# A change to a kernel

A Trainium2 kernel in raw Bass. Each change is traced through the code before it is run; then its result is given, and at the end why.

## The inputs

The reference program's inputs, by name, type and shape:

~~~text
x: float32 [64, 64, 1024]
cond_128: float32 [64, 128]
fside_S_0: float32 [64]
L0_cond_weight: float32 [64, 16, 9]
L0_cond_c_weight: float32 [64, 128]
L0_ffn_kernel: float32 [1024, 1024]
L0_ffn_bias: float32 [1024]
~~~

## The kernel

This version passes the check below.

~~~python
from contextlib import ExitStack
import concourse.bass as bass
from concourse import mybir
ALU = mybir.AluOpType
ACT = mybir.ActivationFunctionType
F32 = mybir.dt.float32
F32R = mybir.dt.float32r
BF16 = mybir.dt.bfloat16
I16 = mybir.dt.int16
AX_X = mybir.AxisListType.X
P = 128
N, C, L = 64, 64, 1024
GROUPS, TAPS, C_DIM = 4, 9, 128
CG = C // GROUPS
Q = P // CG
BLOCKS = L // Q
WIN = BLOCKS + 1
PAD = TAPS // 2
NS = P // CG
TILES = N // NS * GROUPS
F = 1024
HALF = 512
NH = HALF // BLOCKS
JH = HALF // P
TINY = 2.0 ** -126
LAG = (2, 4)
TAIL = LAG[1] + 1
XWIN, XSPLIT, LEVELS, YRING, ORING, RSRING = 4, 3, 6, 5, 4, 8
KB = F // P
K_INT = 4
ACT_K = (1, 3, 5, 7)
def build(nc, xw, xr, wt, cond_t, cw_t, cond_bias, ker, bias, out):
    with ExitStack() as ctx:
        def sb(name, shape, dt):
            return ctx.enter_context(nc.sbuf_tensor(name, shape, dt))
        def ps(name, shape, dt=F32):
            return ctx.enter_context(nc.psum_tensor(name, shape, dt))
        def sem(name):
            return ctx.enter_context(nc.semaphore(name))
        ident = sb("ident", [P, P], F32)
        ident_b = sb("ident_b", [P, P], BF16)
        ones = sb("ones", [P, P], F32)
        mask = sb("mask", [P, NS], F32)
        same = sb("same", [P, CG], F32)
        same_b = sb("same_b", [P, Q, CG], F32)
        warm = sb("warm", [P, 2], F32)
        select = sb("select", [P, N], F32R)
        w_raw = sb("w_raw", [P, 2, Q, GROUPS, CG], F32)
        w_hi = sb("w_hi", [P, 2, GROUPS, Q, CG], F32R)
        w_lo = sb("w_lo", [P, 2, GROUPS, Q, CG], F32R)
        condt = sb("condt", [C_DIM, N], F32)
        cond2 = sb("cond2", [C_DIM, 2, N], F32)
        cwt = sb("cwt", [C_DIM, C], F32)
        cbias = sb("cbias", [1, C], F32)
        ctx_r = sb("ctx_r", [P, C], F32R)
        ctx2 = sb("ctx2", [P, GROUPS, Q, CG], F32R)
        k_raw = sb("k_raw", [P, KB, Q * P], F32)
        k_max = sb("k_max", [P, KB], F32)
        k_scale = sb("k_scale", [P, KB], F32)
        k_inv = sb("k_inv", [P, KB], F32)
        k_int = sb("k_int", [P, K_INT, Q * P], I16)
        k_scale_b = sb("k_scale_b", [P, F], F32)
        kq = sb("kq", [P, Q, F], BF16)
        b_row = sb("b_row", [P, F], F32)
        b_stat = sb("b_stat", [P, 4], F32)
        b_int = sb("b_int", [P, F], I16)
        bq = sb("bq", [P, F], F32)
        xwin = sb("xwin", [P, XWIN, NS * WIN], F32)
        x_hi = sb("x_hi", [P, XSPLIT, NS, WIN], F32R)
        x_lo = sb("x_lo", [P, XSPLIT, NS, WIN], F32R)
        col_max = sb("col_max", [P, 2, NS, Q], F32)
        scale8 = sb("scale8", [P, 2, NS], F32)
        inv8 = sb("inv8", [P, 2, NS], F32)
        picked = sb("picked", [P, 2, NS], F32)
        row_scale = sb("row_scale", [P, RSRING], F32)
        a_int = sb("a_int", [P, 2, NS * BLOCKS], I16)
        a_t = sb("a_t", [P, LEVELS, Q, NS, CG], BF16)
        y = sb("y", [P, YRING, F], F32)
        y_max = sb("y_max", [P, 2], F32)
        y_scale = sb("y_scale", [P, 2], F32)
        y_inv = sb("y_inv", [P, 2], F32)
        y_int = sb("y_int", [P, 2, F], I16)
        o_sb = sb("o_sb", [P, ORING, F], F32)
        conv_ps = ps("conv_ps", [P, 2, 2, HALF])
        dense_ps = ps("dense_ps", [P, 2, HALF])
        small_ps = ps("small_ps", [P, HALF])
        spread_ps = small_ps[:, 0:NS * Q]
        cmax_ps = small_ps[:, NS * Q:NS * Q + NS]
        rmax_ps = small_ps[:, NS * Q + NS:NS * Q + 2 * NS]
        turn_ps = ps("turn_ps", [P, NS, P], I16)
        s = {name: sem(name) for name in (
            "cond_in", "b_in", "ones_made", "ident_made", "ident_b_made", "warm_made",
            "mask_made", "same_made", "same_b_made", "select_made", "cond_made", "ctx_mm",
            "ctx_rounded", "ctx_made", "w_hi_made", "w_lo_made",
            "k_max_made", "k_scale_made", "k_inv_made", "k_rounded_dve", "k_rounded_act",
            "k_turned", "k_taken", "b_max_made", "b_scale_made", "b_inv_made",
            "b_rounded", "b_made",
            "hi_made", "lo_made", "conv_made", "col_max_made", "col_max_masked",
            "max_spread", "row_max_made", "scale_made", "picked_made", "inv_made", "a_rounded", "a_turned",
            "a_made", "dense_made0", "dense_made1", "scaled0", "scaled1", "biased0", "biased1",
            "y_max_made", "y_scale_made", "y_inv_made", "y_rounded", "y_dequantised")}
        w_in = [sem(f"w_in{i}") for i in range(2)]
        xwin_in = [sem(f"xwin_in{i}") for i in range(XWIN)]
        k_in = [sem(f"k_in{i}") for i in range(KB // 2)]
        summed = [sem(f"summed{i}") for i in range(ORING)]
        stored = [sem(f"stored{i}") for i in range(ORING)]
        block = ctx.enter_context(nc.Block())
        def wait(eng, name, value):
            if value > 0:
                eng.wait_ge(s[name] if isinstance(name, str) else name, value)
        def there(t):
            return 0 <= t < TILES
        def half(h):
            return slice(h * HALF, (h + 1) * HALF)
        def nth(t, ring):
            return 16 * (t // ring + 1)
        def k_bank(user):
            return dense_ps[:, user % 2, :]
        K_USERS = (0, 1, 2, 3, "scale0", 4, 5, 6, 7, "scale1")
        def k_taken_of(what):
            return K_USERS.index(what) + 1 if what in K_USERS else 0
        @block.sync
        def _(sp):
            def load_k(pair):
                sp.dma_start(k_raw[:, 2 * pair:2 * pair + 2, :],
                             ker[2 * pair:2 * pair + 2].rearrange("f p d -> p f d")
                             ).then_inc(k_in[pair], 16)
            def load_xwin(t):
                wait(sp, "lo_made", t - XWIN + 1)
                sp.dma_start(xwin[:, t % XWIN, :], xw[t]).then_inc(xwin_in[t % XWIN], 16)
            for ch in range(2):
                sp.dma_start(w_raw[:, ch].rearrange("p q g o -> p (q g o)"), wt[ch]
                             ).then_inc(w_in[ch], 16)
            load_xwin(0)
            load_k(0)
            load_k(1)
            load_xwin(1)
            load_k(2)
            load_k(3)
            load_xwin(2)
            sp.dma_start(b_row[:], bias.partition_broadcast(P)).then_inc(s["b_in"], 16)
            load_xwin(3)
            for k in range(1, TILES + TAIL + 1):
                if XWIN <= k + XWIN - 1 < TILES:
                    load_xwin(k + XWIN - 1)
                t = k - TAIL
                if there(t):
                    at = t % ORING
                    sp.wait_ge(summed[at], nth(t, ORING))
                    sp.dma_start(out[t], o_sb[:, at, :]).then_inc(stored[at], 16)
            for at in range(ORING):
                sp.wait_ge(stored[at], 16 * (TILES // ORING))
        @block.gpsimd
        def _(pool):
            pool.memset(ones[:], 1.0).then_inc(s["ones_made"], 1)
            pool.wait_ge(s["ones_made"], 1)
            pool.affine_select(out=ident[:], in_=ones[:], compare_op=ALU.is_equal, fill=0.0,
                               base=0, pattern=[[-1, P]], channel_multiplier=1
                               ).then_inc(s["ident_made"], 1)
            def split_w(ch):
                pool.wait_ge(s["w_hi_made"], ch + 1)
                pool.tensor_tensor(w_lo[:, ch], w_raw[:, ch].rearrange("p q g o -> p g q o"),
                                   w_hi[:, ch].bitcast(F32), ALU.subtract
                                   ).then_inc(s["w_lo_made"], 1)
            def split(t):
                wait(pool, "hi_made", t + 1)
                wait(pool, "conv_made", t - XSPLIT + 1)
                at = t % XSPLIT
                pool.tensor_tensor(x_lo[:, at].rearrange("p n b -> p (n b)"),
                                   xwin[:, t % XWIN, :],
                                   x_hi[:, at].bitcast(F32).rearrange("p n b -> p (n b)"),
                                   ALU.subtract).then_inc(s["lo_made"], 1)
            def add_bias(t, h):
                wait(pool, "b_made", 1)
                wait(pool, f"scaled{h}", t + 1)
                at = t % YRING
                pool.tensor_tensor(y[:, at, half(h)], y[:, at, half(h)], bq[:, half(h)],
                                   ALU.add).then_inc(s[f"biased{h}"], 1)
            def add_x(t):
                wait(pool, "y_dequantised", t + 1)
                at = t % ORING
                pool.dma_start(o_sb[:, at, :], xr[t], accum_op=ALU.add).then_inc(summed[at], 16)
            for ch in range(2):
                split_w(ch)
            for t in range(2):
                split(t)
            for k in range(TILES + TAIL + 1):
                if there(k + 2):
                    split(k + 2)
                for h in range(2):
                    if there(k - LAG[h]):
                        add_bias(k - LAG[h], h)
                if there(k - TAIL):
                    add_x(k - TAIL)
        @block.scalar
        def _(act):
            act.dma_start(condt[:], cond_t).then_inc(s["cond_in"], 16)
            act.dma_start(cwt[:], cw_t).then_inc(s["cond_in"], 16)
            act.dma_start(cbias[:], cond_bias.unsqueeze(0)).then_inc(s["cond_in"], 16)
            act.wait_ge(s["ones_made"], 1)
            act.activation(warm[:], ones[:, 0:2], ACT.Copy, scale=ones[:, 2:3]
                           ).then_inc(s["warm_made"], 1)
            act.wait_ge(s["ident_made"], 1)
            act.copy(ident_b[:], ident[:]).then_inc(s["ident_b_made"], 1)
            for part in range(2):
                rows = slice(part * N, (part + 1) * N)
                act.copy(select[rows, :], ident[rows, rows]).then_inc(s["select_made"], 1)
            act.wait_ge(s["cond_in"], 48)
            act.copy(cond2[:], condt[:].unsqueeze(1).to_broadcast([C_DIM, 2, N])
                     ).then_inc(s["cond_made"], 1)
            for ch in range(2):
                act.wait_ge(w_in[ch], 16)
                act.copy(w_hi[:, ch], w_raw[:, ch].rearrange("p q g o -> p g q o")
                         ).then_inc(s["w_hi_made"], 1)
            def round_x(t):
                wait(act, xwin_in[t % XWIN], nth(t, XWIN))
                wait(act, "conv_made", t - XSPLIT + 1)
                wait(act, "lo_made", t - XSPLIT + 1)
                act.copy(x_hi[:, t % XSPLIT].rearrange("p n b -> p (n b)"),
                         xwin[:, t % XWIN, :]).then_inc(s["hi_made"], 1)
            def k_round(fb):
                act.wait_ge(s["k_inv_made"], fb // 2 + 1)
                wait(act, "k_taken", k_taken_of(fb - K_INT))
                act.activation(k_int[:, fb % K_INT], k_raw[:, fb, :], ACT.Copy,
                               scale=k_inv[:, fb:fb + 1]).then_inc(s["k_rounded_act"], 1)
            def k_take(user):
                act.wait_ge(s["k_turned"], user + 1)
                what = K_USERS[user]
                if what in ("scale0", "scale1"):
                    ins = act.copy(k_scale_b[:, half(int(what[-1]))], k_bank(user))
                else:
                    ins = act.copy(kq[:, :, what * P:(what + 1) * P],
                                   k_bank(user).bitcast(I16).rearrange("b (q f) -> b q f", q=Q))
                ins.then_inc(s["k_taken"], 1)
            def bias_levels():
                act.wait_ge(s["b_inv_made"], 1)
                act.activation(b_int[:], b_row[:], ACT.Copy, scale=b_stat[:, 2:3]
                               ).then_inc(s["b_rounded"], 1)
                act.wait_ge(s["b_rounded"], 1)
                act.activation(bq[:], b_int[:], ACT.Copy, scale=b_stat[:, 1:2]
                               ).then_inc(s["b_made"], 1)
            def take_levels(t):
                wait(act, "a_turned", t + 1)
                wait(act, "dense_made0", t - LEVELS + 1)
                wait(act, "dense_made1", t - LEVELS + 1)
                act.copy(a_t[:, t % LEVELS].rearrange("b q j o -> b j q o"),
                         turn_ps[:].rearrange("b j (q o) -> b j q o", q=Q)
                         ).then_inc(s["a_made"], 1)
            def quantise(t):
                at, o_at = t % 2, t % ORING
                wait(act, "y_inv_made", t + 1)
                wait(act, "y_dequantised", t - 1)
                act.activation(y_int[:, at], y[:, t % YRING, :], ACT.Copy,
                               scale=y_inv[:, at:at + 1]).then_inc(s["y_rounded"], 1)
                if t >= ORING:
                    act.wait_ge(stored[o_at], nth(t - ORING, ORING))
                wait(act, "y_rounded", t + 1)
                act.activation(o_sb[:, o_at, :], y_int[:, at], ACT.Copy,
                               scale=y_scale[:, at:at + 1]).then_inc(s["y_dequantised"], 1)
            round_x(0)
            k_round(1)
            k_take(0)
            k_take(1)
            round_x(1)
            k_round(3)
            k_take(2)
            k_take(3)
            k_take(4)
            for k in range(TILES + TAIL):
                if there(k - 1):
                    take_levels(k - 1)
                if there(k + 2):
                    round_x(k + 2)
                if k < 2:
                    k_round(5 + 2 * k)
                    k_take(5 + 2 * k)
                    k_take(6 + 2 * k)
                if k == 2:
                    k_take(9)
                if k == 2:
                    bias_levels()
                if there(k - TAIL):
                    quantise(k - TAIL)
        @block.tensor
        def _(pe):
            pe.wait_ge(s["cond_made"], 1)
            pe.matmul(small_ps[:, 0:C], cond2[:].rearrange("d p n -> d (p n)"), cwt[:],
                      start=True, stop=False)
            pe.matmul(small_ps[:, 0:C], ones[0:1, :], cbias[:], start=False, stop=True
                      ).then_inc(s["ctx_mm"], 1)
            def conv(t):
                at, g, n0 = t % 2, t % GROUPS, t // GROUPS * NS
                x_at = t % XSPLIT
                wait(pe, "a_rounded", t - 1)
                wait(pe, "hi_made", t + 1)
                for hs in range(2):
                    ns = slice(n0 + hs * NH, n0 + (hs + 1) * NH)
                    mm = pe.matmul(
                        conv_ps[:, at, hs, :].rearrange("p (n b) -> p n b", n=NH),
                        ctx2[:, g].rearrange("k q o -> k (q o)"),
                        select[:, ns].unsqueeze(2).to_broadcast([P, NH, BLOCKS]),
                        start=True, stop=False, skip_group_check=True)
                for x, w in ((x_hi, w_hi), (x_hi, w_lo), (x_lo, w_hi)):
                    if x is x_lo:
                        wait(pe, "lo_made", t + 1)
                    for ch in range(2):
                        for hs in range(2):
                            mm = pe.matmul(
                                conv_ps[:, at, hs, :].rearrange("p (n b) -> p n b", n=NH),
                                w[:, ch, g].rearrange("p q o -> p (q o)"),
                                x[:, x_at, hs * NH:(hs + 1) * NH, ch:ch + BLOCKS],
                                start=False, stop=False, skip_group_check=True)
                mm.then_inc(s["conv_made"], 1)
            def spread_max(t):
                wait(pe, "col_max_masked", t + 1)
                if t == 0:
                    pe.wait_ge(s["same_b_made"], 1)
                pe.matmul(spread_ps, same_b[:].rearrange("p q o -> p (q o)"),
                          col_max[:, t % 2].rearrange("p n q -> p (n q)"),
                          start=True, stop=True).then_inc(s["max_spread"], 1)
            def turn_levels(t):
                wait(pe, "a_rounded", t + 1)
                wait(pe, "a_made", t)
                for j in range(NS):
                    mm = pe.transpose(turn_ps[:, j, :].bitcast(BF16),
                                      a_int[:, t % 2, j * BLOCKS:(j + 1) * BLOCKS].bitcast(BF16),
                                      ident_b[:])
                mm.then_inc(s["a_turned"], 1)
            def dense(t, h):
                wait(pe, "a_made", t + 1)
                wait(pe, f"scaled{h}", t)
                if t == 0:
                    pe.wait_ge(s["k_taken"], len(K_USERS) - 1 + h)
                for q in range(Q):
                    mm = pe.matmul(dense_ps[:, h, :],
                                   a_t[:, t % LEVELS, q].rearrange("b j o -> b (j o)"),
                                   kq[:, q, half(h)], start=(q == 0), stop=(q == Q - 1))
                mm.then_inc(s[f"dense_made{h}"], 1)
            def k_turn(user):
                wait(pe, "k_taken", user - 1)
                what = K_USERS[user]
                if what in ("scale0", "scale1"):
                    h = int(what[-1])
                    pe.wait_ge(s["k_inv_made"], 2 * (h + 1))
                    for j in range(JH):
                        f = h * JH + j
                        mm = pe.matmul(k_bank(user)[:, j * P:(j + 1) * P],
                                       k_scale[:, f:f + 1].to_broadcast([P, P]), ident[:],
                                       start=True, stop=True)
                else:
                    if what in ACT_K:
                        pe.wait_ge(s["k_rounded_act"], ACT_K.index(what) + 1)
                    else:
                        pe.wait_ge(s["k_rounded_dve"], what // 2 + 1)
                    for q in range(Q):
                        mm = pe.transpose(
                            k_bank(user).bitcast(BF16)[:, q * P:(q + 1) * P],
                            k_int[:, what % K_INT, q * P:(q + 1) * P].bitcast(BF16), ident_b[:])
                mm.then_inc(s["k_turned"], 1)
            pe.wait_ge(s["ident_b_made"], 1)
            pe.wait_ge(s["w_lo_made"], 2)
            pe.wait_ge(s["select_made"], 2)
            pe.wait_ge(s["ctx_made"], 2)
            for k in range(TILES + LAG[1]):
                if there(k):
                    conv(k)
                if k == 0:
                    for user in range(4):
                        k_turn(user)
                if k == 1:
                    for user in range(4, 7):
                        k_turn(user)
                if there(k - 1):
                    turn_levels(k - 1)
                if k == 2:
                    k_turn(9)
                if there(k - LAG[0]):
                    dense(k - LAG[0], 0)
                if there(k):
                    spread_max(k)
                if k == 1:
                    for user in range(7, 9):
                        k_turn(user)
                if there(k - LAG[1]):
                    dense(k - LAG[1], 1)
        @block.vector
        def _(dve):
            dve.wait_ge(s["ident_made"], 1)
            dve.tensor_reduce(mask[:], ident[:].rearrange("p (q o) -> p q o", q=Q), AX_X, ALU.add
                              ).then_inc(s["mask_made"], 1)
            dve.tensor_reduce(same[:], ident[:].rearrange("p (q o) -> p o q", q=Q), AX_X, ALU.add
                              ).then_inc(s["same_made"], 1)
            dve.wait_ge(s["same_made"], 1)
            dve.tensor_copy(same_b[:], same[:].unsqueeze(1).to_broadcast([P, Q, CG])
                            ).then_inc(s["same_b_made"], 1)
            dve.wait_ge(s["ctx_mm"], 1)
            dve.tensor_copy(ctx_r[:], small_ps[:, 0:C]).then_inc(s["ctx_rounded"], 1)
            dve.wait_ge(s["ctx_rounded"], 1)
            dve.tensor_copy(ctx2[0:N], ctx_r[0:N].bitcast(F32).rearrange("k (g o) -> k g o", g=GROUPS)
                            .unsqueeze(2).to_broadcast([N, GROUPS, Q, CG])
                            ).then_inc(s["ctx_made"], 1)
            dve.tensor_tensor(
                ctx2[N:P],
                small_ps[N:P, 0:C].rearrange("k (g o) -> k g o", g=GROUPS)
                .unsqueeze(2).to_broadcast([N, GROUPS, Q, CG]),
                ctx_r[N:P].bitcast(F32).rearrange("k (g o) -> k g o", g=GROUPS)
                .unsqueeze(2).to_broadcast([N, GROUPS, Q, CG]), ALU.subtract
                ).then_inc(s["ctx_made"], 1)
            def k_levels(pair):
                fs = slice(2 * pair, 2 * pair + 2)
                dve.wait_ge(k_in[pair], 16)
                dve.tensor_reduce(k_max[:, fs], k_raw[:, fs, :], AX_X, ALU.max,
                                  apply_absolute_value=True).then_inc(s["k_max_made"], 1)
                dve.wait_ge(s["k_max_made"], pair + 1)
                dve.tensor_scalar(k_scale[:, fs], k_max[:, fs], 1.0 / 127, TINY, ALU.mult,
                                  ALU.max).then_inc(s["k_scale_made"], 1)
                dve.wait_ge(s["k_scale_made"], pair + 1)
                dve.reciprocal(k_inv[:, fs], k_scale[:, fs]).then_inc(s["k_inv_made"], 1)
                dve.wait_ge(s["k_inv_made"], pair + 1)
                fb = 2 * pair
                wait(dve, "k_taken", k_taken_of(fb - K_INT))
                dve.tensor_scalar(k_int[:, fb % K_INT], k_raw[:, fb, :], k_inv[:, fb:fb + 1], None,
                                  ALU.mult).then_inc(s["k_rounded_dve"], 1)
            def bias_scale():
                dve.wait_ge(s["b_in"], 16)
                dve.tensor_reduce(b_stat[:, 0:1], b_row[:], AX_X, ALU.max,
                                  apply_absolute_value=True).then_inc(s["b_max_made"], 1)
                dve.wait_ge(s["b_max_made"], 1)
                dve.tensor_scalar(b_stat[:, 1:2], b_stat[:, 0:1], 1.0 / 32767, TINY, ALU.mult,
                                  ALU.max).then_inc(s["b_scale_made"], 1)
                dve.wait_ge(s["b_scale_made"], 1)
                dve.reciprocal(b_stat[:, 2:3], b_stat[:, 1:2]).then_inc(s["b_inv_made"], 1)
            def scale_half(t, h):
                wait(dve, f"dense_made{h}", t + 1)
                wait(dve, "y_rounded", t - YRING + 1)
                dve.scalar_tensor_tensor(out=y[:, t % YRING, half(h)], in0=dense_ps[:, h, :],
                                         scalar=row_scale[:, t % RSRING:t % RSRING + 1],
                                         in1=k_scale_b[:, half(h)],
                                         op0=ALU.mult, op1=ALU.mult).then_inc(s[f"scaled{h}"], 1)
            def column_max(t):
                wait(dve, "conv_made", t + 1)
                dve.tensor_reduce(cmax_ps,
                                  conv_ps[:, t % 2].rearrange("p h (n b) -> p (h n) b", b=BLOCKS),
                                  AX_X, ALU.max, apply_absolute_value=True
                                  ).then_inc(s["col_max_made"], 1)
                wait(dve, "col_max_made", t + 1)
                wait(dve, "max_spread", t - 1)
                if t == 0:
                    dve.wait_ge(s["mask_made"], 1)
                dve.tensor_tensor(col_max[:, t % 2], cmax_ps.unsqueeze(2).to_broadcast([P, NS, Q]),
                                  mask[:].unsqueeze(1).to_broadcast([P, NS, Q]), ALU.mult
                                  ).then_inc(s["col_max_masked"], 1)
            def levels(t):
                at, r_at = t % 2, t % RSRING
                wait(dve, "max_spread", t + 1)
                dve.tensor_reduce(rmax_ps, spread_ps.rearrange("p (n q) -> p n q", q=Q),
                                  AX_X, ALU.max).then_inc(s["row_max_made"], 1)
                wait(dve, "row_max_made", t + 1)
                dve.tensor_scalar(scale8[:, at], rmax_ps, 1.0 / 127, TINY, ALU.mult,
                                  ALU.max).then_inc(s["scale_made"], 1)
                wait(dve, "scaled1", t - RSRING + 1)
                dve.tensor_tensor_reduce(out=picked[:, at], in0=rmax_ps, in1=mask[:],
                                         scale=1.0 / 127, scalar=0.0, op0=ALU.mult, op1=ALU.add,
                                         accum_out=row_scale[:, r_at:r_at + 1]
                                         ).then_inc(s["picked_made"], 1)
                wait(dve, "scale_made", t + 1)
                dve.reciprocal(inv8[:, at], scale8[:, at]).then_inc(s["inv_made"], 1)
                wait(dve, "inv_made", t + 1)
                wait(dve, "a_turned", t - 1)
                dve.tensor_tensor(a_int[:, at].rearrange("p (n b) -> p n b", b=BLOCKS),
                                  conv_ps[:, at].rearrange("p h (n b) -> p (h n) b", b=BLOCKS),
                                  inv8[:, at].unsqueeze(2).to_broadcast([P, NS, BLOCKS]), ALU.mult
                                  ).then_inc(s["a_rounded"], 1)
            def out_scale(t):
                at = slice(t % 2, t % 2 + 1)
                wait(dve, "biased0", t + 1)
                wait(dve, "biased1", t + 1)
                dve.tensor_reduce(y_max[:, at], y[:, t % YRING, :], AX_X, ALU.max,
                                  apply_absolute_value=True).then_inc(s["y_max_made"], 1)
                wait(dve, "y_max_made", t + 1)
                wait(dve, "y_dequantised", t - 1)
                dve.tensor_scalar(y_scale[:, at], y_max[:, at], 1.0 / 127, TINY, ALU.mult,
                                  ALU.max).then_inc(s["y_scale_made"], 1)
                wait(dve, "y_scale_made", t + 1)
                dve.reciprocal(y_inv[:, at], y_scale[:, at]).then_inc(s["y_inv_made"], 1)
            k_levels(0)
            k_levels(1)
            for k in range(TILES + TAIL):
                if there(k):
                    column_max(k)
                if k < 2:
                    k_levels(2 + k)
                if there(k - TAIL):
                    out_scale(k - TAIL)
                if there(k - LAG[0]):
                    scale_half(k - LAG[0], 0)
                if there(k):
                    levels(k)
                if there(k - LAG[1]):
                    scale_half(k - LAG[1], 1)
                if k == 1:
                    bias_scale()
def kernel(x, cond_128, fside_S_0, L0_cond_weight, L0_cond_c_weight, L0_ffn_kernel, L0_ffn_bias):
    import numpy as np
    import concourse.bacc as bacc
    from concourse.bass_utils import run_bass_kernel_spmd
    x = np.asarray(x).reshape(N // NS, NS, GROUPS, CG, L)
    padded = np.pad(x, ((0, 0),) * 4 + ((PAD, PAD),))
    windows = padded.reshape(N // NS, NS, GROUPS, CG, WIN, Q)[..., ::-1].transpose(0, 2, 5, 3, 1, 4)
    taps = np.asarray(L0_cond_weight).reshape(GROUPS, CG, CG, TAPS)[..., ::-1].transpose(2, 3, 0, 1)
    taps = np.pad(taps.reshape(CG, TAPS, C), ((0, 0), (Q - 1, Q - 1), (0, 0)))
    toeplitz = np.stack([np.stack([taps[:, Q * (1 - ch) + u:Q * (1 - ch) + u + Q]
                                   for u in range(Q)]) for ch in range(2)])
    turned = np.asarray(L0_ffn_kernel).reshape(P, Q, KB, P).transpose(2, 3, 1, 0)
    arrays = {
        "x_windows": windows.reshape(TILES, P, NS * WIN),
        "x_rows": x.transpose(0, 2, 1, 3, 4).reshape(TILES, P, L),
        "taps": toeplitz.reshape(2, P, Q * C),
        "cond_t": np.asarray(cond_128).T,
        "c_weight_t": np.asarray(L0_cond_c_weight).T,
        "cond_bias": np.asarray(fside_S_0),
        "ffn_kernel": turned.reshape(KB, P, Q * P),
        "ffn_bias": np.asarray(L0_ffn_bias),
    }
    arrays = {k: np.ascontiguousarray(v) for k, v in arrays.items()}
    nc = bacc.Bacc("TRN2", target_bir_lowering=False, num_devices=1)
    args = [nc.dram_tensor(k, v.shape, mybir.dt.from_np(v.dtype), kind="ExternalInput").ap()
            for k, v in arrays.items()]
    out = nc.dram_tensor("out", (TILES, P, F), F32, kind="ExternalOutput").ap()
    build(nc, *args, out)
    got = run_bass_kernel_spmd(nc, [arrays], core_ids=[0]).results[0]["out"]
    return np.ascontiguousarray(got.reshape(N // NS, GROUPS, NS, CG, F).transpose(0, 2, 1, 3, 4)
                                ).reshape(N, C, F)
~~~

## The check

Each version is built for the chip and then run in the instruction-level simulator with its race detector on. The run must end, and the outputs must be finite and agree with the reference within bounds. A version can fail by a data race, a semaphore race, a deadlock, NaN or inf, wrong values, a read of memory that it has not written, or a refusal by the build. The simulator fills memory that was never written with NaN and refuses most reads of bytes that still belong to an earlier tile.

## Change 1, to the kernel above

~~~diff
--- before.py
+++ after.py
@@ -25,10 +25,13 @@
 TINY = 2.0 ** -126
 LAG = (2, 4)
 TAIL = LAG[1] + 1
-XWIN, XSPLIT, LEVELS, YRING, ORING, RSRING = 4, 3, 6, 5, 4, 8
+XWIN, XSPLIT, LEVELS, YRING, ORING, RSRING = 4, 3, 6, 5, 5, 8
 KB = F // P
 K_INT = 4
-ACT_K = (1, 3, 5, 7)
+ACT_K = (1, 3)
+DVE_K = (0, 2, 4, 5, 6, 7)
+WARM = 2
+LAST = TILES - 1
 def build(nc, xw, xr, wt, cond_t, cw_t, cond_bias, ker, bias, out):
     with ExitStack() as ctx:
         def sb(name, shape, dt):
@@ -98,12 +101,14 @@
             "hi_made", "lo_made", "conv_made", "col_max_made", "col_max_masked",
             "max_spread", "row_max_made", "scale_made", "picked_made", "inv_made", "a_rounded", "a_turned",
             "a_made", "dense_made0", "dense_made1", "scaled0", "scaled1", "biased0", "biased1",
-            "y_max_made", "y_scale_made", "y_inv_made", "y_rounded", "y_dequantised")}
+            "y_max_made", "y_scale_made", "y_inv_made", "y_rounded", "y_dequantised", "o_made", "last_rounded", "last_made")}
         w_in = [sem(f"w_in{i}") for i in range(2)]
         xwin_in = [sem(f"xwin_in{i}") for i in range(XWIN)]
         k_in = [sem(f"k_in{i}") for i in range(KB // 2)]
-        summed = [sem(f"summed{i}") for i in range(ORING)]
+        x_in = [sem(f"x_in{i}") for i in range(ORING)]
         stored = [sem(f"stored{i}") for i in range(ORING)]
+        def conv_cols(at):
+            return conv_ps[:, at].rearrange("p h (n b) -> p (h n) b", b=BLOCKS)
         block = ctx.enter_context(nc.Block())
         def wait(eng, name, value):
             if value > 0:
@@ -115,7 +120,7 @@
         def nth(t, ring):
             return 16 * (t // ring + 1)
         def k_bank(user):
-            return dense_ps[:, user % 2, :]
+            return dense_ps[:, user % 2 if user < 5 else 1, :]
         K_USERS = (0, 1, 2, 3, "scale0", 4, 5, 6, 7, "scale1")
         def k_taken_of(what):
             return K_USERS.index(what) + 1 if what in K_USERS else 0
@@ -140,16 +145,30 @@
             load_xwin(2)
             sp.dma_start(b_row[:], bias.partition_broadcast(P)).then_inc(s["b_in"], 16)
             load_xwin(3)
+            def load_x(t):
+                at = t % ORING
+                if t >= ORING:
+                    sp.wait_ge(stored[at], nth(t - ORING, ORING))
+                sp.dma_start(o_sb[:, at, :], xr[t]).then_inc(x_in[at], 16)
+            def store(t):
+                sp.wait_ge(s["o_made"], t + 1)
+                sp.dma_start(out[t], o_sb[:, t % ORING, :]).then_inc(stored[t % ORING], 16)
+            def store_last():
+                for h in range(2):
+                    sp.wait_ge(s["last_made"], h + 1)
+                    sp.dma_start(out[LAST][:, half(h)], o_sb[:, LAST % ORING, half(h)]
+                                 ).then_inc(stored[LAST % ORING], 16)
             for k in range(1, TILES + TAIL + 1):
                 if XWIN <= k + XWIN - 1 < TILES:
                     load_xwin(k + XWIN - 1)
-                t = k - TAIL
-                if there(t):
-                    at = t % ORING
-                    sp.wait_ge(summed[at], nth(t, ORING))
-                    sp.dma_start(out[t], o_sb[:, at, :]).then_inc(stored[at], 16)
+                if there(k - TAIL + 2):
+                    load_x(k - TAIL + 2)
+                if 0 <= k - TAIL - 1 < LAST:
+                    store(k - TAIL - 1)
+            store_last()
             for at in range(ORING):
-                sp.wait_ge(stored[at], 16 * (TILES // ORING))
+                sp.wait_ge(stored[at], nth(LAST - (LAST - at) % ORING, ORING)
+                           + 16 * (at == LAST % ORING))
         @block.gpsimd
         def _(pool):
             pool.memset(ones[:], 1.0).then_inc(s["ones_made"], 1)
@@ -170,27 +189,20 @@
                                    xwin[:, t % XWIN, :],
                                    x_hi[:, at].bitcast(F32).rearrange("p n b -> p (n b)"),
                                    ALU.subtract).then_inc(s["lo_made"], 1)
-            def add_bias(t, h):
-                wait(pool, "b_made", 1)
-                wait(pool, f"scaled{h}", t + 1)
-                at = t % YRING
-                pool.tensor_tensor(y[:, at, half(h)], y[:, at, half(h)], bq[:, half(h)],
-                                   ALU.add).then_inc(s[f"biased{h}"], 1)
             def add_x(t):
+                at = t % ORING
                 wait(pool, "y_dequantised", t + 1)
-                at = t % ORING
-                pool.dma_start(o_sb[:, at, :], xr[t], accum_op=ALU.add).then_inc(summed[at], 16)
+                pool.wait_ge(x_in[at], nth(t, ORING))
+                pool.tensor_tensor(o_sb[:, at, :], y[:, t % YRING, :], o_sb[:, at, :], ALU.add
+                                   ).then_inc(s["o_made"], 1)
             for ch in range(2):
                 split_w(ch)
             for t in range(2):
                 split(t)
-            for k in range(TILES + TAIL + 1):
+            for k in range(TILES + TAIL):
                 if there(k + 2):
                     split(k + 2)
-                for h in range(2):
-                    if there(k - LAG[h]):
-                        add_bias(k - LAG[h], h)
-                if there(k - TAIL):
+                if 0 <= k - TAIL < LAST:
                     add_x(k - TAIL)
         @block.scalar
         def _(act):
@@ -220,7 +232,6 @@
                          xwin[:, t % XWIN, :]).then_inc(s["hi_made"], 1)
             def k_round(fb):
                 act.wait_ge(s["k_inv_made"], fb // 2 + 1)
-                wait(act, "k_taken", k_taken_of(fb - K_INT))
                 act.activation(k_int[:, fb % K_INT], k_raw[:, fb, :], ACT.Copy,
                                scale=k_inv[:, fb:fb + 1]).then_inc(s["k_rounded_act"], 1)
             def k_take(user):
@@ -246,48 +257,79 @@
                 act.copy(a_t[:, t % LEVELS].rearrange("b q j o -> b j q o"),
                          turn_ps[:].rearrange("b j (q o) -> b j q o", q=Q)
                          ).then_inc(s["a_made"], 1)
+            def round_levels(t):
+                at = t % 2
+                wait(act, "inv_made", t + 1)
+                wait(act, "a_turned", t - 1)
+                for n in range(NS):
+                    ins = act.activation(a_int[:, at, n * BLOCKS:(n + 1) * BLOCKS],
+                                         conv_cols(at)[:, n, :], ACT.Copy,
+                                         scale=inv8[:, at, n:n + 1])
+                ins.then_inc(s["a_rounded"], 1)
             def quantise(t):
-                at, o_at = t % 2, t % ORING
                 wait(act, "y_inv_made", t + 1)
                 wait(act, "y_dequantised", t - 1)
-                act.activation(y_int[:, at], y[:, t % YRING, :], ACT.Copy,
-                               scale=y_inv[:, at:at + 1]).then_inc(s["y_rounded"], 1)
-                if t >= ORING:
-                    act.wait_ge(stored[o_at], nth(t - ORING, ORING))
+                act.activation(y_int[:, t % 2], y[:, t % YRING, :], ACT.Copy,
+                               scale=y_inv[:, t % 2:t % 2 + 1]).then_inc(s["y_rounded"], 1)
                 wait(act, "y_rounded", t + 1)
-                act.activation(o_sb[:, o_at, :], y_int[:, at], ACT.Copy,
-                               scale=y_scale[:, at:at + 1]).then_inc(s["y_dequantised"], 1)
+                act.activation(y[:, t % YRING, :], y_int[:, t % 2], ACT.Copy,
+                               scale=y_scale[:, t % 2:t % 2 + 1]).then_inc(s["y_dequantised"], 1)
+            def quantise_last():
+                at = LAST % 2
+                wait(act, "y_inv_made", LAST + 1)
+                wait(act, "y_dequantised", LAST - 1)
+                for h in range(2):
+                    act.activation(y_int[:, at, half(h)], y[:, LAST % YRING, half(h)], ACT.Copy,
+                                   scale=y_inv[:, at:at + 1]).then_inc(s["last_rounded"], 1)
             round_x(0)
             k_round(1)
             k_take(0)
             k_take(1)
             round_x(1)
-            k_round(3)
-            k_take(2)
-            k_take(3)
-            k_take(4)
-            for k in range(TILES + TAIL):
-                if there(k - 1):
-                    take_levels(k - 1)
-                if there(k + 2):
-                    round_x(k + 2)
-                if k < 2:
-                    k_round(5 + 2 * k)
-                    k_take(5 + 2 * k)
-                    k_take(6 + 2 * k)
+            for k in range(TILES + TAIL - 1):
                 if k == 2:
-                    k_take(9)
-                if k == 2:
+                    take_levels(1)
+                    k_take(5)
+                    k_take(6)
+                    round_x(4)
                     bias_levels()
+                elif k == 3:
+                    k_take(7)
+                    k_take(8)
+                    take_levels(2)
+                    round_x(5)
+                else:
+                    if k == 4:
+                        k_take(9)
+                    if there(k - 1):
+                        take_levels(k - 1)
+                    if there(k + 2):
+                        round_x(k + 2)
+                if k == 0:
+                    k_round(3)
+                    k_take(2)
+                    k_take(3)
+                    k_take(4)
                 if there(k - TAIL):
                     quantise(k - TAIL)
+                if there(k):
+                    round_levels(k)
+            quantise_last()
         @block.tensor
         def _(pe):
+            def warm_up():
+                for i in range(WARM):
+                    pe.matmul(dense_ps[:, 1, :].rearrange("p (i f) -> p i f", f=P), ident[:],
+                              ident[:].unsqueeze(1).to_broadcast([P, JH, P]),
+                              start=True, stop=True)
+            pe.wait_ge(s["ident_made"], 1)
+            warm_up()
             pe.wait_ge(s["cond_made"], 1)
             pe.matmul(small_ps[:, 0:C], cond2[:].rearrange("d p n -> d (p n)"), cwt[:],
                       start=True, stop=False)
             pe.matmul(small_ps[:, 0:C], ones[0:1, :], cbias[:], start=False, stop=True
                       ).then_inc(s["ctx_mm"], 1)
+            warm_up()
             def conv(t):
                 at, g, n0 = t % 2, t % GROUPS, t // GROUPS * NS
                 x_at = t % XSPLIT
@@ -328,7 +370,7 @@
                 mm.then_inc(s["a_turned"], 1)
             def dense(t, h):
                 wait(pe, "a_made", t + 1)
-                wait(pe, f"scaled{h}", t)
+                wait(pe, f"biased{h}", t)
                 if t == 0:
                     pe.wait_ge(s["k_taken"], len(K_USERS) - 1 + h)
                 for q in range(Q):
@@ -337,7 +379,7 @@
                                    kq[:, q, half(h)], start=(q == 0), stop=(q == Q - 1))
                 mm.then_inc(s[f"dense_made{h}"], 1)
             def k_turn(user):
-                wait(pe, "k_taken", user - 1)
+                wait(pe, "k_taken", user if user > 5 else user - 1)
                 what = K_USERS[user]
                 if what in ("scale0", "scale1"):
                     h = int(what[-1])
@@ -351,7 +393,7 @@
                     if what in ACT_K:
                         pe.wait_ge(s["k_rounded_act"], ACT_K.index(what) + 1)
                     else:
-                        pe.wait_ge(s["k_rounded_dve"], what // 2 + 1)
+                        pe.wait_ge(s["k_rounded_dve"], DVE_K.index(what) + 1)
                     for q in range(Q):
                         mm = pe.transpose(
                             k_bank(user).bitcast(BF16)[:, q * P:(q + 1) * P],
@@ -361,28 +403,41 @@
             pe.wait_ge(s["w_lo_made"], 2)
             pe.wait_ge(s["select_made"], 2)
             pe.wait_ge(s["ctx_made"], 2)
+            def k_turns(first, last):
+                for user in range(first, last + 1):
+                    k_turn(user)
             for k in range(TILES + LAG[1]):
+                if k == 4:
+                    k_turn(9)
                 if there(k):
                     conv(k)
                 if k == 0:
-                    for user in range(4):
-                        k_turn(user)
+                    k_turns(0, 1)
                 if k == 1:
-                    for user in range(4, 7):
-                        k_turn(user)
-                if there(k - 1):
+                    k_turns(2, 4)
+                if k == 3:
+                    k_turns(7, 8)
+                if k in (2, 3, TILES):
+                    dense(k - LAG[0], 0)
+                    if k == TILES:
+                        dense(k - LAG[1], 1)
                     turn_levels(k - 1)
-                if k == 2:
-                    k_turn(9)
-                if there(k - LAG[0]):
-                    dense(k - LAG[0], 0)
-                if there(k):
+                    if k == 2:
+                        k_turns(5, 6)
+                    if there(k):
+                        spread_max(k)
+                elif k == 1:
                     spread_max(k)
-                if k == 1:
-                    for user in range(7, 9):
-                        k_turn(user)
-                if there(k - LAG[1]):
-                    dense(k - LAG[1], 1)
+                    turn_levels(k - 1)
+                else:
+                    if there(k - 1):
+                        turn_levels(k - 1)
+                    if there(k - LAG[0]):
+                        dense(k - LAG[0], 0)
+                    if there(k):
+                        spread_max(k)
+                    if there(k - LAG[1]):
+                        dense(k - LAG[1], 1)
         @block.vector
         def _(dve):
             dve.wait_ge(s["ident_made"], 1)
@@ -417,10 +472,12 @@
                 dve.wait_ge(s["k_scale_made"], pair + 1)
                 dve.reciprocal(k_inv[:, fs], k_scale[:, fs]).then_inc(s["k_inv_made"], 1)
                 dve.wait_ge(s["k_inv_made"], pair + 1)
-                fb = 2 * pair
-                wait(dve, "k_taken", k_taken_of(fb - K_INT))
-                dve.tensor_scalar(k_int[:, fb % K_INT], k_raw[:, fb, :], k_inv[:, fb:fb + 1], None,
-                                  ALU.mult).then_inc(s["k_rounded_dve"], 1)
+                for fb in (2 * pair, 2 * pair + 1):
+                    if fb in DVE_K:
+                        wait(dve, "k_taken", k_taken_of(fb - K_INT))
+                        dve.tensor_scalar(k_int[:, fb % K_INT], k_raw[:, fb, :],
+                                          k_inv[:, fb:fb + 1], None, ALU.mult
+                                          ).then_inc(s["k_rounded_dve"], 1)
             def bias_scale():
                 dve.wait_ge(s["b_in"], 16)
                 dve.tensor_reduce(b_stat[:, 0:1], b_row[:], AX_X, ALU.max,
@@ -432,11 +489,16 @@
                 dve.reciprocal(b_stat[:, 2:3], b_stat[:, 1:2]).then_inc(s["b_inv_made"], 1)
             def scale_half(t, h):
                 wait(dve, f"dense_made{h}", t + 1)
-                wait(dve, "y_rounded", t - YRING + 1)
-                dve.scalar_tensor_tensor(out=y[:, t % YRING, half(h)], in0=dense_ps[:, h, :],
+                dve.scalar_tensor_tensor(out=dense_ps[:, h, :], in0=dense_ps[:, h, :],
                                          scalar=row_scale[:, t % RSRING:t % RSRING + 1],
                                          in1=k_scale_b[:, half(h)],
                                          op0=ALU.mult, op1=ALU.mult).then_inc(s[f"scaled{h}"], 1)
+            def add_bias(t, h):
+                wait(dve, f"scaled{h}", t + 1)
+                wait(dve, "b_made", 1)
+                wait(dve, "o_made", t - YRING + 1)
+                dve.tensor_tensor(y[:, t % YRING, half(h)], dense_ps[:, h, :], bq[:, half(h)],
+                                  ALU.add).then_inc(s[f"biased{h}"], 1)
             def column_max(t):
                 wait(dve, "conv_made", t + 1)
                 dve.tensor_reduce(cmax_ps,
@@ -465,12 +527,6 @@
                                          ).then_inc(s["picked_made"], 1)
                 wait(dve, "scale_made", t + 1)
                 dve.reciprocal(inv8[:, at], scale8[:, at]).then_inc(s["inv_made"], 1)
-                wait(dve, "inv_made", t + 1)
-                wait(dve, "a_turned", t - 1)
-                dve.tensor_tensor(a_int[:, at].rearrange("p (n b) -> p n b", b=BLOCKS),
-                                  conv_ps[:, at].rearrange("p h (n b) -> p (h n) b", b=BLOCKS),
-                                  inv8[:, at].unsqueeze(2).to_broadcast([P, NS, BLOCKS]), ALU.mult
-                                  ).then_inc(s["a_rounded"], 1)
             def out_scale(t):
                 at = slice(t % 2, t % 2 + 1)
                 wait(dve, "biased0", t + 1)
@@ -483,23 +539,36 @@
                                   ALU.max).then_inc(s["y_scale_made"], 1)
                 wait(dve, "y_scale_made", t + 1)
                 dve.reciprocal(y_inv[:, at], y_scale[:, at]).then_inc(s["y_inv_made"], 1)
+            def add_x_last():
+                at, o_at = LAST % 2, LAST % ORING
+                dve.wait_ge(x_in[o_at], nth(LAST, ORING))
+                for h in range(2):
+                    dve.wait_ge(s["last_rounded"], h + 1)
+                    dve.scalar_tensor_tensor(out=o_sb[:, o_at, half(h)], in0=y_int[:, at, half(h)],
+                                             scalar=y_scale[:, at:at + 1],
+                                             in1=o_sb[:, o_at, half(h)],
+                                             op0=ALU.mult, op1=ALU.add
+                                             ).then_inc(s["last_made"], 1)
             k_levels(0)
-            k_levels(1)
             for k in range(TILES + TAIL):
                 if there(k):
                     column_max(k)
-                if k < 2:
-                    k_levels(2 + k)
+                if k < 3:
+                    k_levels(1 + k)
                 if there(k - TAIL):
                     out_scale(k - TAIL)
                 if there(k - LAG[0]):
                     scale_half(k - LAG[0], 0)
                 if there(k):
                     levels(k)
+                if k == 1:
+                    bias_scale()
+                if there(k - LAG[0]):
+                    add_bias(k - LAG[0], 0)
                 if there(k - LAG[1]):
                     scale_half(k - LAG[1], 1)
-                if k == 1:
-                    bias_scale()
+                    add_bias(k - LAG[1], 1)
+            add_x_last()
 def kernel(x, cond_128, fside_S_0, L0_cond_weight, L0_cond_c_weight, L0_ffn_kernel, L0_ffn_bias):
     import numpy as np
     import concourse.bacc as bacc
~~~

### Trace

1. Hunks in order.
 - Constants: ORING 4 to 5, ACT_K shortened to (1, 3), new DVE_K, WARM, LAST = 31.
 - Semaphores: o_made, last_rounded, last_made and x_in added, summed dropped; helper conv_cols.
 - k_bank: users 5 and up all take dense_ps bank 1.
 - SP: load_x, store and store_last replace the single store.
 - Pool: add_bias removed, add_x becomes a tensor_tensor on o_sb and y.
 - ACT: k_round loses a wait, round_levels is added (a_int, conv_ps), quantise writes back into y, quantise_last is added, k_take calls are reordered.
 - PE: warm_up on dense_ps bank 1, dense waits on biased, k_turn waits changed, loop order changed.
 - DVE: k_int rounds for DVE_K, scale_half in place in PSUM, add_bias, add_x_last, a_int write removed, k_levels spread over k = 0..2.

2. Space. Sum per partition: ident to select 2152; w_raw, w_hi and w_lo 12288; condition tensors and ctx 3584; k_raw 32768; k stats 96; k_int 8192; k_scale_b 4096; kq 16384; bias tensors 10256; xwin 16512; x_hi and x_lo 24768; col_max to row_scale 736; a_int 4096; a_t 12288; y 20480; y stats and y_int 4120; o_sb 20480. The total is 193296 bytes, under about 208 KiB. PSUM: conv 4 banks, dense 2, small 1, turn 1, which is 8. It fits.

3. warm_up. It writes `dense_ps[:, 1, :]` with ident as both operands, after `pe.wait_ge(s["ident_made"], 1)`. Output is 4 × 128 fp32, one bank. The next user of bank 1 is k_turn(1), also on PE, and the Trainium skill (TensorE) says MATMULs start and complete in program order. No other engine reads bank 1 before k_turned 2. Closed.

4. PE at k = 0: conv(0) needs hi_made 1 and lo_made 1, from ACT round_x(0) and Pool split(0). Then `k_turns(0, 1)`: user 0 waits k_rounded_dve 1 (k_levels(0), before the DVE loop), user 1 waits k_rounded_act 1 (k_round(1), k_inv_made 1). The else branch does spread_max(0), which waits for col_max_masked 1 from column_max(0). All arrive. k_turned = 2.

5. PE at k = 1: conv(1), with `wait(pe, "a_rounded", t - 1)` = 0. Then `k_turns(2, 4)`. User 2: k_taken 1, k_rounded_dve DVE_K.index(2)+1 = 2, from k_levels(1) in DVE trip 0. User 3: k_taken 2, k_rounded_act 2 from k_round(3) in ACT trip 0, needing k_inv_made 2. User 4 (scale0): k_taken 3, k_inv_made 2. ACT trip 0 does k_take(2), (3), (4), then round_levels(0), which needs inv_made 1; DVE levels(0) needs max_spread 1, already given. spread_max(1) needs col_max_masked 2 from DVE trip 1. turn_levels(0) needs a_rounded 1. All arrive. k_turned = 5 and k_taken can reach 5.

6. Are k_int slots safe when k_round drops its k_taken wait? ACT now rounds only blocks 1 and 3, the first users of slots 1 and 3. Blocks 5 and 7 are DVE writes after `wait(dve, "k_taken", k_taken_of(fb - K_INT))`: 2 and 4, both reachable with the five takes. Block 6 needs 3. The slots are protected.

7. PE at k = 2. conv(2) waits a_rounded 1, hi_made 3, lo_made 3: fine. Then, `if k in (2, 3, TILES)`, the first call is `dense(k - LAG[0], 0)` = dense(0, 0). Its waits: a_made 1 (ACT take_levels(0) in trip 1, after a_turned 1, arrives); biased0 with value 0, skipped; and, for t = 0, `pe.wait_ge(s["k_taken"], len(K_USERS) - 1 + h)`. K_USERS has 10 entries, so the value is 9 for h = 0. Does anything allow k_taken to reach 9 here?

8. The only increment of k_taken is at the end of k_take(user), after `act.wait_ge(s["k_turned"], user + 1)`. k_turned is incremented only by k_turn on PE. Users 5 and 6 are turned by `k_turns(5, 6)` at k = 2, which stands after dense(0, 0); users 7 and 8 come at k = 3; user 9 at k = 4. At the wait, k_turned is 5, so k_taken stops at 5. In the former order users 0 to 8 were turned by the end of k = 1, so the value 9 could be met. The diff leaves the constant and moves the turns behind it. PE waits for 9 forever.

9. Can another queue free it? ACT trip 2 starts with take_levels(1), waiting a_turned 2; turn_levels(1) on PE is also after dense(0, 0). ACT stops there. DVE in trip 2 runs column_max(2) (conv_made 3), k_levels(3) (k_taken 3 and 4), then scale_half(0, 0) stops on dense_made0 1. Pool add_x(0) would wait y_dequantised 1, and SP store(0) waits o_made 1. Nobody else raises k_taken. The cycle closes on every schedule.

10. Could a race be reported in the part that does run? round_levels issues eight ACTIVATEs and increments a_rounded only on the last. The Trainium skill (PSUM) calls the ScalarE queue strict FIFO and ties an attached update to completion, but does not say outright that an earlier ACTIVATE's write has landed by then. That leaves a small doubt for PE's turn_levels(0) reading a_int. Banks: in trip 1 DVE column_max(1) reads conv_ps[1] banks while ACT round_levels(0) reads conv_ps[0] banks, so they differ. conv(2) overwrites conv_ps[0] after a_rounded 1, and inv_made 1 behind it follows column_max(0). Bank small_ps stays between PE and DVE: spread_max(1) waits col_max_masked 2, issued after levels(0). No clear conflict.

11. Operands. round_levels reads fp32 PSUM and writes int16 SBUF with a [P, 1] scale: legal. add_bias on DVE takes one PSUM and one SBUF input; scale_half writes fp32 to PSUM. Pool add_x touches only SBUF. add_x_last has y_int and o_sb, both in SBUF from partition 0. No refusal appears.

12. Later places, briefly. Final SP waits: at = 1 is LAST % 5, nth(31, 5) = 112 plus 16 = 128, matching six earlier stores and two halves; at = 0 has nth(30, 5) = 112, seven stores. These agree, but are never reached.

13. Weighing. The certain fault is dense(0, 0) waiting for k_taken 9 with only five users turned before it on the same in-order queue. The a_int completion question in step 10 is only possible. The forecast is that the run should stop with PE, ACT and DVE waiting on each other in trip 2.

Verdict before the run: it deadlocks (chance of passing: 2 in 100).

### Result

The version deadlocked.

~~~text
DeadlockException: Deadlock detected!
simulate(): machine quiescent with 30 timeline(s) still parked — deadlock:
  core 0 I-1325: parked on SemWait { wait: SyncWait { sync_type: semaphore, id: 122, ant_name: Some("k_taken"), wait_mode: sem_ge_imm, wait_value: Some(9), wait_reg: None }, receive_overhead_ns: 29 }
  core 0 I-268: parked on SemWait { wait: SyncWait { sync_type: semaphore, id: 128, ant_name: Some("hi_made"), wait_mode: sem_ge_imm, wait_value: Some(5), wait_reg: None }, receive_overhead_ns: 8 }
  core 0 I-2957: parked on SemWait { wait: SyncWait { sync_type: semaphore, id: 141, ant_name: Some("dense_made0"), wait_mode: sem_ge_imm, wait_value: Some(1), wait_reg: None }, receive_overhead_ns: 7 }
[cut]
~~~

## Trying a fix

Steps 7 and 8 found it: the printed `k_taken` 9 is the wait of `dense(0, 0)`. `hi_made` 5 fits `split(4)`, `dense_made0` 1 `scale_half(0, 0)`; the message is cut. Half 0 needs only users 0 to 4, so count 5; half 1 needs all 10.

~~~diff
--- before.py
+++ after.py
@@ -373,5 +373,5 @@
                 wait(pe, f"biased{h}", t)
                 if t == 0:
-                    pe.wait_ge(s["k_taken"], len(K_USERS) - 1 + h)
+                    pe.wait_ge(s["k_taken"], len(K_USERS) // 2 * (h + 1))
                 for q in range(Q):
                     mm = pe.matmul(dense_ps[:, h, :],
~~~

Count 5 covers kernel blocks 0 to 3, `scale0` and the last turn in bank 0; it is reached from trip 1. Count 10 follows `k_turn(9)` in trip 4, before `dense(0, 1)`. New overlap: `k_take` writes columns of `kq` for blocks 4 to 7 while `dense` reads the other half; the bytes are disjoint. Recounting the later waits to the final stores shows no second cycle. The eight ACTIVATEs behind one `a_rounded` remain a small doubt. Chance of passing: 87 in 100.

The patched version passed the check.

The run confirms that the wait was the fault: the patch changes only the count of half 0, from 9 to 5, since half 1 had 10 before, and the version finishes with agreeing outputs (it was not run on a chip). It cures the fault: takes are counted in the order of `K_USERS`, so 5 covers users 0 to 4, on which half 0 rests, and 10 covers users 5 to 9, on which half 1 rests. Half 1 does not need the data of all ten users, as the text before the run has it; its count is 10 because its users are the last five. No order is added and no part of the change is given up.

## Why change 1 failed

The rule comes from the code: a wait must not ask for increments that depend on instructions queued behind it on the same engine. Before the change, PE turned users 0 to 8 by the end of k = 1, ahead of `dense(0, 0)`, so the old total protected these lines without blocking them.

By the code a chip would hang too: only ACT increments `k_taken`, and its sixth take needs a turn that PE issues behind this wait (not run).

The trace in hindsight. Steps 7 and 8 decided it, with the right values 9 and 5.

Step 9 is false on two stopping places. "Pool add_x(0) would wait y_dequantised 1": Pool stops earlier, in `split(4)` at k = 2 on hi_made 5, because `round_x(4)` stands behind `take_levels(1)`. "SP store(0) waits o_made 1": with lo_made stuck at 4, SP stops in `load_xwin(8)` at k = 5 on lo_made 5, while `store(0)` comes at k = 6 (by the code, not seen in the message).

The a_int doubt of step 10 is unchanged in the patched version. The simulator's check accepts it there, which settles nothing about the chip.

To carry over. When a change moves producer instructions later on an in-order queue, recount every wait on increments that follow from them, and compare its value with the increments that can come without any instruction queued behind that wait.
